# A change to a kernel

A Trainium2 kernel in raw Bass. Each change is traced through the code before it is run; then its result is given, and at the end why.

## The inputs

From the reference program:

~~~python
kernel_name = 'mk_macaron_d2_jaxref_r8_8c9dd1'
~~~

The reference program's inputs, by name, type and shape:

~~~text
L0_attn_x: float32 [4, 512, 128]
L0_attn_W_qkv: float32 [128, 3072]
L0_attn_RF: float32 [16, 64, 64]
L0_attn_W_out: float32 [1024, 128]
L0_attn_b_out: float32 [128]
L0_ffn_w_gate: float32 [16, 128]
L0_ffn_w1_e: float32 [16, 64, 128]
L0_ffn_w3_e: float32 [16, 64, 128]
L0_ffn_w2_e: float32 [16, 128, 64]
L0_ffn_w1_s: float32 [128, 128]
L0_ffn_w3_s: float32 [128, 128]
L0_ffn_w2_s: float32 [128, 128]
L1_attn_w_qkv: float32 [128, 3072]
L1_attn_w_o: float32 [1024, 128]
L1_attn_log_p: float32 [16, 1, 1]
L1_attn_log_a: float32 [16, 1, 1]
L1_attn_w1: float32 [32, 32]
L1_attn_b1: float32 [32]
L1_attn_w2: float32 [32, 16]
L1_attn_b2: float32 [16]
L1_ffn_Wg: float32 [128, 512]
L1_ffn_bg: float32 [512]
L1_ffn_Wu: float32 [128, 512]
L1_ffn_bu: float32 [512]
L1_ffn_Wd: float32 [512, 128]
L1_ffn_bd: float32 [128]
L1_ffn_Wq: float32 [128, 512]
L1_ffn_keys: float32 [4, 64, 2, 64]
L1_ffn_down_embed: float32 [512, 128]
L1_ffn_up_embed: float32 [512, 128]
~~~

## The kernel

This version passes the check below. Parts that the changes do not touch are left out, as marked.

~~~python
from contextlib import ExitStack
from concourse import bass, mybir
F32 = mybir.dt.float32
F16 = mybir.dt.float16
BF16 = mybir.dt.bfloat16
ALU = mybir.AluOpType
ACT = mybir.ActivationFunctionType
AX_X = mybir.AxisListType.X
EPS = 1e-5
FFN0A, ATT0, FFN0B, FFN1A, ATT1, FFN1B = range(6)
def x_count(stage, c):
    if stage < ATT1:
        return 4 * stage + c + 1
    return 16 + 4 * (c + 1) if stage == ATT1 else 32 + c + 1
class Steps:
    def __init__(self, e, sem):
        self.e, self.sem, self.n = e, sem, 0
    def done(self, ins):
        ins.then_inc(self.sem, 1)
        self.n += 1
    def now(self):
        self.e.wait_ge(self.sem, self.n)
class Beside:
    def __init__(self):
        self.waiting, self.finished = [], set()
    def add(self, key, work):
        self.waiting.append((key, work))
    def tick(self, n=1):
        for _ in range(n):
            if self.waiting:
                key, work = self.waiting[0]
                if next(work, key) is key:
                    self.waiting.pop(0)
                    self.finished.add(key)
    def through(self, key):
        while key not in self.finished:
            self.tick()
def weave(main, side, ratio):
    debt = 0
    for _ in main:
        debt += ratio
        while debt >= 1:
            debt -= 1
            next(side, None)
    for _ in side:
        pass
def build(nc, t, out):
    with ExitStack() as ctx:
        def sb(name, shape, dt=F32):
            return ctx.enter_context(nc.sbuf_tensor(name, shape, dt))
        PS = [ctx.enter_context(nc.psum_tensor(f"ps{i}", [128, 512], F32)) for i in range(8)]
        S = {n: ctx.enter_context(nc.semaphore(n)) for n in (
            "l_x0 l_x1 l_x2 l_x3 l_id l_w13 l_cst l_w2 l_a0 l_f1 l_a1 l_dst l_wa l_park l_back l_out "
            "dve_step act_step "
            "ones gate_hi gate_lo w13_hi w13_lo sel fold fold_hi fold_lo whi wlo "
            "x var std xn xnT xth xtl gate sig spl splT ct "
            "g0 u0 c0 silu0 y0 h0 down0 "
            "zero kvm kvh kvl qm pq outer kvb kvbT kvt kwm kw nm nspl nsplT nct dm div res "
            "tab_a tab_v tab_m tab_h kn_a kn "
            "rk rkc dd mx e8 xe ex msk scl msk3 wg sum bk pt g1 u1 s1 h1 down1 "
            "qkm rope ropesum qh ql vx vm vh vl sc bias cut_h cut_d cut_p turn turned hidden gelu mixed refined masked "
            "neg exp halfT half_h half_l pv normed product"
        ).split()}
        x = sb("x", [128, 16, 128])
        xth = sb("xth", [128, 2048], F16)
        xtl = sb("xtl", [128, 2048], F16)
        idf = sb("idf", [128, 128])
        idb = sb("idb", [128, 128], BF16)
        ones = sb("ones", [128, 128])
        tri = sb("tri", [128, 4, 4])
        small = sb("small", [128, 1024])
        park = sb("park", [128, 4096])
        def half(a, n):
            return park[:, a:a + n // 2].bitcast(F16)
        wgu_h, wgu_l = half(0, 1024), half(512, 1024)
        wk_h, wk_l = half(1024, 512), half(1280, 512)
        de_h, de_l = half(1536, 512), half(1792, 512)
        wdue = park[:, 2048:3072].rearrange("p (b n) -> p b n", b=8)
        parked = nc.dram_tensor("parked", (128, 3072), F32, kind="Internal").ap()
        bgu = sb("bgu", [128, 8])
        rows = sb("rows", [1, 256])
        wa_h, wa_l = sb("wa_h", [128, 5120], F16), sb("wa_l", [128, 5120], F16)
        wo_h, wo_l = sb("wo_h", [128, 1024], F16), sb("wo_l", [128, 1024], F16)
        cs = sb("cs", [128, 2, 512])
        ws_h, ws_l = sb("ws_h", [128, 128], F16), sb("ws_l", [128, 128], F16)
        idh = sb("idh", [128, 128], F16)
        w2b = sb("w2b", [128, 64])
        b1c = sb("b1c", [128, 1])
        b2r = sb("b2r", [128, 1])
        ct_h, ct_l = sb("ct_h", [128, 640], F16), sb("ct_l", [128, 640], F16)
        pa = sb("pa", [128, 4])
        pab = sb("pab", [128, 2, 16])
# ... lines 93 to 96 left out
        def r0(n, dt=F32):
            nonlocal o
            w = n if dt == F32 else n // 2
            v = reg0[:, o:o + w]
            o += w
            return v if dt == F32 else v.bitcast(dt)
# ... lines 103 to 112 left out
        NW = 24608
        work = sb("work", [128, NW])
        def wk(a, n, dt=F32):
            assert a + n <= NW
            v = work[:, a:a + n]
            return v if dt == F32 else v.bitcast(dt)
# ... lines 119 to 132 left out
        HALVES = [(wv_h, wv_l, s_wv), (wgu_h, wgu_l, s_gu), (de_h, de_l, s_de)]
        HALVES += [(wa_h[:, 1024 * i:1024 * i + 1024], wa_l[:, 1024 * i:1024 * i + 1024], s_wa[i]) for i in range(5)]
        HALVES += [(wo_h[:, :], wo_l[:, :], s_wo)]
        FOLDS = [(wq_h, wq_l, s_qk, 0, s_rf, 0), (wq_h, wq_l, s_qk, 4, s_rf, 4), (wkr_h, wkr_l, s_qk, 8, s_rf, 0),
# ... lines 137 to 142 left out
        XH = [park[:, 3072 + 512 * i:3584 + 512 * i].rearrange("p (t d) -> p t d", t=4) for i in range(2)]
        G = wk(24024, 400)
# ... lines 145 to 155 left out
        def ln_bank(L, c):
            return PS[6] if (L == 0 and c == 0) or L == 5 else PS[7]
        def ln_slot(L, c):
            return XH[1] if L == 5 else XH[c % 2]
        def routed(L):
            return L in (0, 2)
        def route_index(L, c):
            return (0 if L == 0 else 4) + c
        H = [wk(4608 * i, 4608).rearrange("p (b n) -> p b n", b=9) for i in range(2)]
        SG0 = [wk(9216 + 512 * i, 512) for i in range(3)]
        HU = [wk(10752 + 512 * i, 512) for i in range(3)]
        PKH, PKL = (wk(2048 * i, 2048, F16).rearrange("p (t n) -> p t n", t=4) for i in range(2))
        VH, VL = (wk(4096 + 2064 * i, 2064, F16).rearrange("p (t b n) -> p t b n", t=4, b=8) for i in range(2))
        KVB = wk(12320, 1024).rearrange("p (b n) -> p b n", b=8)
        KS = wk(13344, 16).rearrange("p (b n) -> p b n", b=8)
        NR = wk(13360, 64).rearrange("p (t e) -> p t e", t=4)
        NRf = wk(13360, 64)
        PQS = [wk(a, 4096).rearrange("p (b n) -> p b n", b=8) for a in (8224, 16496)]
        KVT = wk(13424, 1024).rearrange("p (b n) -> p b n", b=8)
        KWS = [wk(14448 + 1024 * i, 1024).rearrange("p (b n) -> p b n", b=8) for i in range(2)]
        OUTER = ((4, (0, 1, 2)), (5, (3, 4, 5)), (6, (6, 7)))
        PT = wk(0, 8192).rearrange("p (b n) -> p b n", b=4)
        HF = wk(8192, 4096).rearrange("p (b n) -> p b n", b=8)
        SG1 = [wk(12288 + 512 * i, 512) for i in range(2)]
        SM = [wk(13312 + 512 * i, 512) for i in range(2)]
        DD = [wk(14336, 2048), wk(16384, 2048), scr[:, 0:2048]]
        EE = [wk(18432 + 512 * i, 512) for i in range(8)]
        TK = [wk(22528 + 416 * i, 416) for i in range(3)]
        FA = wk(0, 8192)
        QH, QL, KH, KL = (wk(8192 + 2048 * i, 2048, F16).rearrange("p (b n) -> p b n", b=8) for i in range(4))
        vx = scr[:, :].bitcast(F16).rearrange("p (i s h d) -> p i s h d", i=2, s=2, h=16)
        VX = [(vx[:, i, 0], vx[:, i, 1]) for i in range(2)]
        VX += [tuple(wk(16384 + 1040 * i + 520 * j, 520, F16).rearrange("p (h d) -> p h d", h=16) for j in range(2))
               for i in range(2)]
        TB = [wk(18464 + 256 * i, 256, F16) for i in range(4)]
        HL = [v.rearrange("p (g s n) -> p g s n", g=8, s=2)
              for v in (wk(19488, 512, F16), wk(20000, 512, F16), half(3072, 1024))]
        GB = [wk(20512 + 512 * i, 512) for i in range(4)]
        PB = [park[:, 512 * i:512 * i + 512] for i in range(4)]
        TP = [wk(22560, 512, F16), half(2048, 1024), half(2560, 1024)]
        mxc = wk(23072, 256).rearrange("p (h q) -> p h q", h=16)
        OO = wk(23584, 1024)
        dummy = small[:, 864:865]
        mx = small[:, 832:848]
# ... lines 200 to 397 left out
        def split_thrice(e, dv, src, c, sem):
            r = slice(4 * c, 4 * c + 4)
            dv.done(e.tensor_copy(spl[:, r, 0, :], src))
            dv.now()
            dv.done(e.tensor_tensor(rem[:, r, :], src, spl[:, r, 0, :], ALU.subtract))
            dv.now()
            dv.done(e.tensor_copy(spl[:, r, 1, :], rem[:, r, :]))
            dv.now()
            e.tensor_tensor(spl[:, r, 2, :], rem[:, r, :], spl[:, r, 1, :], ALU.subtract).then_inc(sem, 1)
# ... lines 407 to 436 left out
        def folds_vector(e):
            for f, (hi, lo, left, a, right, b) in enumerate(FOLDS):
                e.wait_ge(S["fold_hi"], f + 1)
                q = 512 * (f % 2)
                e.tensor_tensor(lo[:, q:q + 512], PS[7][:, :], hi[:, q:q + 512], ALU.subtract).then_inc(S["fold_lo"], 1)
                yield
            for _ in range(3):
                yield
# ... lines 445 to 502 left out
        def ffn0_tensor(e, r, beside, follow):
            for c in range(5):
                weave(ffn0_up_tensor(e, r, c, beside) if c < 4 else [],
                      ffn0_down_tensor(e, r, c - 1, beside, follow) if c > 0 else iter(()), 0.6)
# ... lines 507 to 523 left out
            def residual(c):
                e.wait_ge(S["down0"], 4 * r + c + 1)
                xv = x[:, 4 * c:4 * c + 4, :].rearrange("p t d -> p (t d)")
                e.scalar_tensor_tensor(out=xv, in0=PS[6][:, :], scalar=0.5, in1=xv, op0=ALU.mult,
                                       op1=ALU.add).then_inc(S["x"], 1)
                beside.add(("ln", follow, c), ln_vector(e, dv, follow, c))
# ... lines 530 to 620 left out
        def att0_fold_tensor(e, c):
            for q in range(2):
                e.wait_ge(S["kvb"], 3 * c + 2 + q)
                for n in range(4):
                    i = e.transpose(PS[5 + q][:, 128 * n:128 * n + 128], KVB[:, 4 * q + n, :], idf[:, :])
                i.then_inc(S["kvbT"], 1)
            for q in range(2):
                e.wait_ge(S["kvt"], 2 * c + q + 1)
                for n in range(4):
                    p = 4 * q + n
                    i = e.matmul(PS[5 + q][:, 128 * n:128 * n + 128], KVT[:, p, :], wout[:, p, :], start=True, stop=True)
                i.then_inc(S["kwm"], 1)
        def att0_normalizers_tensor(e, c, beside):
            PQ = PQS[c % 2]
# ... lines 635 to 666 left out
        def att0_result_tensor(e, c, beside):
            PQ, KW = PQS[c % 2], KWS[c % 2]
# ... lines 669 to 685 left out
        def att0_tensor(e, beside):
            none = iter(())
            for c in range(5):
                new, old = c < 4, c > 0
                weave(att0_keys_tensor(e, c, beside) if new else [],
                      att0_normalizers_tensor(e, c - 1, beside) if old else none, 1)
                weave(att0_outer_tensor(e, c) if new else [], att0_divided_tensor(e, c - 1, beside) if old else none, 1)
                weave(att0_queries_tensor(e, c, beside) if new else [],
                      att0_result_tensor(e, c - 1, beside) if old else none, 1.4)
                if new:
                    att0_fold_tensor(e, c)
# ... lines 697 to 739 left out
        def att0_vector(e, dv, beside):
# ... lines 741 to 745 left out
            def normalized(c):
                e.wait_ge(S["nm"], c + 1)
                dv.done(e.tensor_scalar(NRf, PS[6][:, 0:64], 1e-6, None, ALU.add))
                dv.now()
                dv.done(e.reciprocal(NRf, NRf))
                dv.now()
                split_thrice(e, dv, NR, c, S["nspl"])
            def divided(c, p):
                if p == 0:
                    e.wait_ge(S["nsplT"], c + 1)
                    e.tensor_copy(ctb[:, 512 * c:512 * c + 512], PS[5][0:48, 0:256].bitcast(BF16)).then_inc(S["nct"], 1)
                e.wait_ge(S["dm"], 8 * c + p + 1)
                PQ = PQS[c % 2]
                e.tensor_tensor(PQ[:, p, :], PQ[:, p, :], PS[p % 4][:, :], ALU.mult).then_inc(S["div"], 1)
                if c == 3:
                    beside.tick(1)
# ... lines 762 to 809 left out
        def tables_scalar(e):
# ... lines 811 to 815 left out
            e.activation(pa[:, 0:2], pa[:, 0:2], ACT.Ln, bias=1.0)
            e.activation(pab[:, :, :], pab[:, :, :], ACT.Ln, bias=1.0).then_inc(S["tab_a"], 1)
            e.wait_ge(S["tab_a"], 1)
            e.activation(kt, kt, ACT.Ln, scale=pa[:, 1:2], bias=1.0).then_inc(S["tab_a"], 1)
            e.activation(ws_h[:, :], w1d, ACT.Copy).then_inc(S["tab_a"], 1)
            for i, (b, r) in enumerate(((4, slice(0, 512)), (6, slice(512, 640)))):
                e.wait_ge(S["tab_m"], i + 1)
                e.activation(ct_h[:, r], PS[b][:, 0:r.stop - r.start], ACT.Copy).then_inc(S["tab_h"], 1)
            e.wait_ge(S["down0"], 8)
            for h in range(16):
                e.activation(kn[:, h, :], dn, ACT.Ln, scale=pab[:, 1, h:h + 1], bias=1.0).then_inc(S["kn_a"], 1)
        def tables_vector(e, dv):
            e.wait_ge(S["tab_a"], 1)
# ... lines 829 to 842 left out
        def tables_tensor(e):
            e.wait_ge(S["tab_v"], 2)
            e.wait_ge(S["x"], x_count(FFN0B, 3))
            for b, r in ((4, slice(0, 512)), (6, slice(512, 640))):
                e.matmul(PS[b][:, 0:r.stop - r.start], w1k[0:64, :], kt[0:64, r], start=True,
                         stop=True).then_inc(S["tab_m"], 1)
            e.matmul(PS[5][:, 0:1], w1d[64:128, :], b2r[64:128, :], start=True, stop=True).then_inc(S["tab_m"], 1)
        def tables_gpsimd(e):
            e.wait_ge(S["tab_v"], 1)
            for h in range(16):
                e.wait_ge(S["kn_a"], h + 1)
                e.tensor_scalar(kn[:, h, :], kn[:, h, :], pab[:, 0, h:h + 1], b2b[:, h:h + 1], ALU.mult,
                                ALU.add).then_inc(S["kn"], 1)
        def ffn1_stage(r):
            return (FFN1A, 3) if r == 0 else (FFN1B, 5)
# ... lines 858 to 876 left out
            def back(i):
                n = 16 * r + i
                e.wait_ge(S["sum"], n + 1)
                if n >= 2:
                    e.wait_ge(S["pt"], n - 1)
                for q in range(4):
                    j = e.transpose(PS[2 + i % 2][:, 128 * q:128 * q + 128], EE[4 * i % 8][:, 128 * q:128 * q + 128],
                                    idf[:, :])
                j.then_inc(S["bk"], 1)
# ... lines 886 to 942 left out
        def ffn1_scalar(e, r, beside, follow):
            stage, L = ffn1_stage(r)
            def rank(i):
                n = 16 * r + i
                beside.through(("ln", L, i // 4))
                e.wait_ge(S["rk"], n + 1)
                if n >= 2:
                    e.wait_ge(S["mx"], n - 1)
                    e.wait_ge(S["dd"], 4 * (n - 1))
                e.activation(SM[i % 2], PS[4][:, :], ACT.Copy).then_inc(S["rkc"], 1)
            def exps(i):
# ... lines 954 to 958 left out
                for h in range(4):
# ... lines 960 to 964 left out
                    e.activation(EE[(4 * i + h) % 8], dd[:, 512 * h:512 * h + 512], ACT.Exp,
                                 bias=nm[:, h:h + 1]).then_inc(S["ex"], 1)
            def scaled(i):
                n = 16 * r + i
                rz = TK[i % 3][:, 392:396]
                for k, h in enumerate((0, 2)):
                    ee = EE[(4 * i + h) % 8]
                    e.wait_ge(S["msk"], 2 * n + k + 1)
                    e.activation(ee, ee, ACT.Copy, scale=rz[:, h:h + 1]).then_inc(S["scl"], 1)
            def back(i):
                n = 16 * r + i
                e.wait_ge(S["bk"], n + 1)
                e.activation(PT[:, :, 128 * i:128 * i + 128], PS[2 + i % 2][:, :].rearrange("p (b n) -> p b n", b=4),
                             ACT.Copy).then_inc(S["pt"], 1)
            def up(c):
                for b in range(8):
                    z = 8 * (4 * r + c) + b
                    if b == 4:
                        back(4 * c + 3)
                    e.wait_ge(S["g1"], z + 1)
                    if z >= 2:
                        e.wait_ge(S["h1"], z - 1)
                    if b < 4:
                        e.activation(SG1[b % 2], PS[b % 2][:, :], ACT.Silu, bias=bgu[:, b:b + 1]).then_inc(S["s1"], 1)
                    else:
                        e.activation(SG1[b % 2], PS[b % 2][:, :], ACT.Silu).then_inc(S["s1"], 1)
# ... lines 991 to 1081 left out
            def down(c):
                e.wait_ge(S["down1"], 4 * r + c + 1)
                xv = x[:, 4 * c:4 * c + 4, :].rearrange("p t d -> p (t d)")
                e.scalar_tensor_tensor(out=xv, in0=PS[4][:, :], scalar=0.5, in1=xv, op0=ALU.mult,
                                       op1=ALU.add).then_inc(S["x"], 1)
                if follow is not None:
                    beside.add(("ln", follow, c), ln_vector(e, dv, follow, c))
# ... lines 1089 to 1116 left out
            def summed(i):
                n = 16 * r + i
                e.wait_ge(S["wg"], n + 1)
                a, b = EE[4 * i % 8], EE[(4 * i + 2) % 8]
                e.tensor_tensor(a, a, b, ALU.add).then_inc(S["sum"], 1)
# ... lines 1122 to 1126 left out
        def unit(u):
            c, it = u // 4, u % 4
            return c, it, 128 * it, 128 * (it + 1)
        def order_of(u):
            nq = 4 * (u % 4 + 1)
            return list(range(nq - 4, nq)) + list(range(nq - 4))
        def steps_of(u):
            return [(q, k) for q in order_of(u) for k in range(2)]
        BLOCK0 = [sum(4 * (v % 4 + 1) for v in range(u)) for u in range(17)]
        STEP0 = [2 * b for b in BLOCK0]
        TURN_BANK, HALF_BANK = {}, {}
        count = 0
        for u in range(16):
            for n in range(8 * (u % 4 + 1)):
                TURN_BANK[STEP0[u] + n] = 2 + count % 2
                count += 1
                if n == 1 and u > 0:
                    HALF_BANK[18 * u - 1] = 2 + count % 2
                    count += 1
            for h in range(17):
                HALF_BANK[18 * u + h] = 2 + count % 2
                count += 1
        HALF_BANK[18 * 16 - 1] = 2 + count % 2
        SCORE_BANKS, PV_BANKS = (4, 0, 1), (6, 7, 5)
        def qk_place(c, j, used):
            if c == 0:
                ring = PB + GB
                return j % 2, 4 + j % 2, ring[2 * j % 8], ring[(2 * j + 1) % 8]
            return 6, 7, PB[used % 4], PB[(used + 1) % 4]
        def pb_window(u):
            return 16 * u + 32 * ((u + 1) // 4 if u < 15 else 3)
        bank_free = {}
        def att1_ln_bank_free(e, c):
            e.wait_ge(*bank_free[6])
            bank_free[6] = (S["xtl"], 20 + c + 1)
        def att1_tensor(e, beside):
# ... lines 1163 to 1165 left out
            e.wait_ge(S["wlo"], 9)
            def take(b, sem, value):
                if b in bank_free:
                    e.wait_ge(*bank_free[b])
                bank_free[b] = (sem, value)
                return PS[b]
            def proj_t(o_, n, c, sem):
                s_ = slice(512 * c, 512 * c + 512)
                e.matmul(o_, wa_h[:, n:n + 128], xth[:, s_], start=True, stop=False)
                e.matmul(o_, wa_h[:, n:n + 128], xtl[:, s_], start=False, stop=False)
                e.matmul(o_, wa_l[:, n:n + 128], xth[:, s_], start=False, stop=True).then_inc(sem, 1)
            def project_qk(c, j):
                J = 16 * c + j
                n = 128 * (j // 2) + 2048 * (j % 2)
                b0, b1, _, _ = qk_place(c, j, 0)
                proj_t(take(b0, S["rope"], 2 * J + 1)[:, :], n, c, S["qkm"])
                proj_t(take(b1, S["rope"], 2 * J + 2)[:, :], n + 1024, c, S["qkm"])
            def project_v(c):
                for j in range(4):
                    s_ = slice(128 * (4 * c + j), 128 * (4 * c + j) + 128)
                    for n in range(2):
                        o_ = take(n, S["vl"], 8 * c + 2 * j + n + 1)[:, :]
                        w = slice(4096 + 512 * n, 4608 + 512 * n)
                        e.matmul(o_, xth[:, s_], wa_h[:, w], start=True, stop=False)
                        e.matmul(o_, xth[:, s_], wa_l[:, w], start=False, stop=False)
                        e.matmul(o_, xtl[:, s_], wa_h[:, w], start=False, stop=True).then_inc(S["vm"], 1)
            def score(u, h):
                c, it, i0, J = unit(u)
                if it == 0 and h == 0:
                    e.wait_ge(S["ql"], 16 * c + 16)
                o_ = take(SCORE_BANKS[(16 * u + h) % 3], S["bias"], 16 * u + h + 1)[:, 0:J]
                r = slice(64 * (h % 2), 64 * (h % 2) + 64)
                qh, ql, kh, kl = (QH[r, h // 2, i0:i0 + 128], QL[r, h // 2, i0:i0 + 128], KH[r, h // 2, 0:J],
                                  KL[r, h // 2, 0:J])
                e.matmul(o_, ql, kh, start=True, stop=False)
                e.matmul(o_, qh, kh, start=False, stop=False)
                e.matmul(o_, qh, kl, start=False, stop=True).then_inc(S["sc"], 1)
            def turn(u, n):
                T, B = STEP0[u] + n, BLOCK0[u] + n // 2
                if n == 0:
                    e.wait_ge(S["cut_d"], u + 1)
                elif n % 2 == 0:
                    e.wait_ge(S["cut_p"], B - u)
                v = take(TURN_BANK[T], S["turned"], T + 1)[:, 0:256].bitcast(F16)
                for g in range(4):
                    w = 128 * (3 - g)
                    i = e.transpose(v[:, w:w + 128], HL[B % 3][:, 4 * (n % 2) + g].rearrange("p s n -> p (s n)"), idh[:, :])
                i.then_inc(S["turn"], 1)
            def sliding(tab, n):
                v = tab[:, n:n + 128]
                return bass.AP(v.tensor, v.offset, [[640, 128], [4, 4], [1, 128]])
            def hidden_and_mix(u, nh, nm):
                steps = steps_of(u)
                if nh is not None:
                    q, k = steps[nh]
                    T = STEP0[u] + nh
                    bk = take(4 + T % 2, S["gelu"], T + 1)
                    o4 = bk[:, :].rearrange("p (g n) -> p g n", g=4)
                    n = 128 + 128 * (u % 4) - 32 * q - 16 * k - 12
                if nm is not None:
                    M = STEP0[u] + nm
                    if nm % 2 == 0:
                        take(M // 2 % 2, S["refined"], M // 2 + 1)
                    wb = PS[M // 2 % 2]
                for g in range(4):
                    if nh is not None:
                        if g < 2:
                            e.matmul(o4, idh[:, :], sliding((ct_h, ct_l)[g], n), start=g == 0, stop=False)
                        else:
                            if g == 2:
                                e.wait_ge(S["turned"], T + 1)
                            i = e.matmul(bk[:, :], (ws_h, ws_l)[g - 2][:, :], TB[T % 4], start=False, stop=g == 3)
                            if g == 3:
                                i.then_inc(S["hidden"], 1)
                    if nm is not None:
                        if g == 0:
                            e.wait_ge(S["gelu"], M + 1)
                        w, f = 256 * (nm % 2) + 64 * g, 128 * (3 - g)
                        i = e.matmul(wb[:, w:w + 64], GB[M % 4][:, f:f + 128], w2b[:, :], start=True, stop=True)
                        if g == 3:
                            i.then_inc(S["mixed"], 1)
            def output_turned(u, q):
                n = 18 * u + 16 + q
                bk = take(HALF_BANK[n], S["half_l"], n + 1)
                e.wait_ge(S["normed"], 4 * u + 2 + 2 * q)
                for i in range(4):
                    w = 512 * q + 128 * i
                    j = e.transpose(bk[:, 128 * i:128 * i + 128], OO[:, w:w + 128], idf[:, :])
                j.then_inc(S["halfT"], 1)
            def product(u):
                c, it, i0, J = unit(u)
                o_ = take(7, S["x"], 16 + u + 1)[:, 0:128]
                e.wait_ge(S["half_l"], 18 * u + 18)
                for q in range(2):
# ... lines 1260 to 1268 left out
            def between(u):
                if u > 0:
                    output_turned(u - 1, 1)
                    yield
                if u % 4 == 3 and u < 15:
                    for j in range(16):
                        project_qk(u // 4 + 1, j)
                        yield
                        yield
            def mlp(u, more):
                n_steps = 8 * (u % 4 + 1)
                for n in range(n_steps + 3):
                    if n < n_steps:
                        turn(u, n)
                    hidden_and_mix(u, n - 1 if 1 <= n <= n_steps else None, n - 3 if n >= 3 else None)
                    beside.tick(1)
                    if n >= 1:
                        next(more, None)
            def window(u):
                c, it, i0, J = unit(u)
                if u < 15:
                    score(u + 1, 0)
                if u > 0:
                    product(u - 1)
                for k in range(1, 18):
                    if k <= 16:
                        n = 18 * u + k - 1
                        bk = take(HALF_BANK[n], S["half_l"], n + 1)
                        e.wait_ge(S["exp"], 16 * u + k)
                        pb = PB[(pb_window(u) + k - 1) % 4]
# ... lines 1299 to 1306 left out
                    if k >= 2:
                        h = k - 2
                        b = PV_BANKS[(4 * u + h // 4) % 3]
                        if h % 4 == 0:
                            take(b, S["normed"], 4 * u + h // 4 + 1)
                        if h == 0 and it == 0:
                            e.wait_ge(S["vl"], 8 * c + 8)
                        e.wait_ge(S["half_l"], 18 * u + h + 1)
                        o_ = PS[b][:, 65 * (h % 4):65 * (h % 4) + 65]
                        tb = TP[h % 3]
                        for jt in range(it + 1):
                            n = 128 * jt
                            vh, vl = VX[jt][0][:, h, :], VX[jt][1][:, h, :]
                            e.matmul(o_, tb[:, 512 + n:640 + n], vh, start=jt == 0, stop=False)
                            e.matmul(o_, tb[:, n:n + 128], vh, start=False, stop=False)
# ... lines 1322 to 1335 left out
        def att1_scalar(e, beside):
            beside.through(("ln", 4, 3))
            pb_done = {}
            def project_qk(c, j):
                J = 16 * c + j
                used = pb_window(4 * c - 1) - 32 + 2 * j if c else 0
                _, _, ra, rb = qk_place(c, j, used)
                p, hi = j // 2, (QH, KH)[j % 2]
                e.wait_ge(S["ropesum"], J + 1)
                if c and j == 0:
                    e.wait_ge(S["sc"], 64 * c)
                e.activation(hi[:, p, :], ra, ACT.Copy).then_inc(S["qh"], 1)
                if c:
                    pb_done[used % 4] = (S["ql"], J + 1)
                    pb_done[(used + 1) % 4] = None
            def project_v(c):
                for j in range(4):
                    for n in range(2):
                        e.wait_ge(S["vm"], 8 * c + 2 * j + n + 1)
                        if c == j == n == 0:
                            e.wait_ge(S["vx"], 1)
                        v = PS[n][:, :].rearrange("p (h d) -> p h d", h=8)
                        e.activation(VX[j][0][:, 8 * n:8 * n + 8, 0:64], v, ACT.Copy).then_inc(S["vh"], 1)
            def cut(u, m):
                B = BLOCK0[u] + m
                q = order_of(u)[m]
                v = FA[:, 512 * q:512 * q + 512].rearrange("p (g n) -> p g n", g=8)
                if m == 0:
                    e.wait_ge(S["bias"], 16 * u + 16)
                if B >= 3:
                    e.wait_ge(S["turn"], 2 * (B - 3) + 2)
                e.activation(HL[B % 3][:, :, 0, :], v, ACT.Copy).then_inc(S["cut_h"], 1)
            def halves(n, J):
                u, h = n // 18, n % 18
                e.wait_ge(S["halfT"], n + 1)
                if h in (1, 2) and u > 0:
                    e.wait_ge(S["product"], u)
                elif n >= 3:
                    e.wait_ge(S["pv"], 16 * u + h - 2 if h else 16 * u)
                e.activation(TP[n % 3][:, 0:J], PS[HALF_BANK[n]][:, 0:J], ACT.Copy).then_inc(S["half_h"], 1)
            def between(u):
                if u > 0:
                    halves(18 * u - 1, 512)
                    yield
                if u % 4 == 3 and u < 15:
                    for j in range(16):
                        project_qk(u // 4 + 1, j)
                        yield
                        yield
            def mlp(u, more):
                n_steps = 8 * (u % 4 + 1)
                cut(u, 0)
                cut(u, 1)
                e.activation(small[:, 865:866], dummy, ACT.Gelu)
                for n in range(n_steps + 3):
                    if n < n_steps and n % 2 == 0 and n // 2 + 2 < n_steps // 2:
                        cut(u, n // 2 + 2)
                    if 1 <= n <= n_steps:
                        T = STEP0[u] + n - 1
                        e.wait_ge(S["hidden"], T + 1)
                        if T >= 4:
                            e.wait_ge(S["mixed"], T - 3)
                        e.activation(GB[T % 4], PS[4 + T % 2][:, :], ACT.Gelu, bias=b1c[:, 0:1]).then_inc(S["gelu"], 1)
                    beside.tick(1)
                    if n >= 1:
                        next(more, None)
                e.activation(small[:, 865:866], dummy, ACT.Exp)
            def window(u):
# ... lines 1404 to 1406 left out
                F = FA[:, 0:16 * J].rearrange("p (a h b) -> p a h b", h=16, b=4)
                for k in range(18):
                    if k < 16:
# ... lines 1410 to 1415 left out
                        e.activation(PB[s_][:, 0:J].rearrange("p (a b) -> p a b", b=4), F[:, 0:J // 4, k, :], ACT.Exp,
                                     bias=mx[:, k:k + 1]).then_inc(S["exp"], 1)
                    if 1 <= k <= 16:
                        halves(18 * u + k - 1, J)
                    if k == 17:
                        halves(18 * u + 16, 512)
            e.wait_ge(S["vx"], 1)
            for j in range(16):
                project_qk(0, j)
# ... lines 1425 to 1434 left out
        def att1_vector(e, dv, beside):
# ... lines 1436 to 1439 left out
            for v in VX:
                e.memset(v[0][:, :, 64:65], 1.0)
                i = e.memset(v[1][:, :, 64:65], 0.0)
            i.then_inc(S["vx"], 1)
            e.wait_ge(S["l_park"], 16)
            pb_done = {}
            def project_qk(c, j):
                J = 16 * c + j
                used = pb_window(4 * c - 1) - 32 + 2 * j if c else 0
                b0, b1, ra, rb = qk_place(c, j, used)
                e.wait_ge(S["qkm"], 2 * J + 1)
                if c and pb_done.get(used % 4):
                    e.wait_ge(*pb_done[used % 4])
                if c == 0 and j >= 4:
                    e.wait_ge(S["ql"], j - 3)
                e.tensor_tensor(ra, PS[b0][:, :], cs[:, 0, :], ALU.mult).then_inc(S["rope"], 1)
                e.wait_ge(S["qkm"], 2 * J + 2)
                if c and pb_done.get((used + 1) % 4):
                    e.wait_ge(*pb_done[(used + 1) % 4])
                e.tensor_tensor(rb, PS[b1][:, :], cs[:, 1, :], ALU.mult).then_inc(S["rope"], 1)
                if c == 0:
                    e.wait_ge(S["rope"], 2 * J + 2)
                    e.tensor_tensor(ra, ra, rb, ALU.add).then_inc(S["ropesum"], 1)
                else:
                    pb_done[used % 4] = (S["ql"], J + 1)
                    pb_done[(used + 1) % 4] = (S["ropesum"], J + 1)
            def project_v(c):
                for j in range(4):
                    for n in range(2):
                        e.wait_ge(S["vh"], 8 * c + 2 * j + n + 1)
                        v = PS[n][:, :].rearrange("p (h d) -> p h d", h=8)
                        hi, lo = (y[:, 8 * n:8 * n + 8, 0:64] for y in VX[j])
                        e.tensor_tensor(lo, v, hi, ALU.subtract).then_inc(S["vl"], 1)
            def add_bias(u, h):
                c, it, i0, J = unit(u)
                F = FA[:, 0:16 * J].rearrange("p (a h b) -> p a h b", h=16, b=4)
                e.wait_ge(S["sc"], 16 * u + h + 1)
                if u > 0:
                    e.wait_ge(S["exp"], 16 * (u - 1) + h + 1)
                bk = PS[SCORE_BANKS[(16 * u + h) % 3]]
                e.scalar_tensor_tensor(out=F[:, 0:J // 4, h, :], in0=bk[:, 0:J].rearrange("p (a b) -> p a b", b=4),
                                       scalar=0.125, in1=kn[:, h, 512 - J:512].rearrange("p (a b) -> p a b", b=4),
                                       op0=ALU.mult, op1=ALU.add).then_inc(S["bias"], 1)
            def halves(n, J):
                e.wait_ge(S["half_h"], n + 1)
                tb, bk = TP[n % 3], PS[HALF_BANK[n]]
                e.tensor_tensor(tb[:, 512:512 + J], bk[:, 0:J], tb[:, 0:J], ALU.subtract).then_inc(S["half_l"], 1)
            def residual(u):
                c, it, i0, J = unit(u)
                e.wait_ge(S["product"], u + 1)
                xv = x[:, 4 * c + it, :]
                e.tensor_tensor(xv, PS[7][:, 0:128], xv, ALU.add).then_inc(S["x"], 1)
                if it == 3:
                    beside.add(("ln", 5, c), ln_vector(e, dv, 5, c))
            def between(u):
                if u > 0:
                    halves(18 * u - 1, 512)
                    yield
                if u % 4 == 3 and u < 15:
                    for j in range(16):
                        project_qk(u // 4 + 1, j)
                        yield
                        yield
            def peak(u, m):
                q = order_of(u)[m]
                v = FA[:, 512 * q:512 * q + 512].rearrange("p (a h b) -> p a h b", h=16, b=4)
                if m < 4:
                    e.wait_ge(S["masked"], 4 * u + m + 1)
                else:
                    e.wait_ge(S["refined"], BLOCK0[u] + m + 1)
                dv.done(e.tensor_reduce(mxc[:, :, q], v.rearrange("p a h b -> p h a b"), mybir.AxisListType.XY, ALU.max))
            def mlp(u, more):
                nq = 4 * (u % 4 + 1)
                n_steps = 2 * nq
                B = BLOCK0[u]
                q0 = order_of(u)[0]
                v = FA[:, 512 * q0:512 * q0 + 512].rearrange("p (g n) -> p g n", g=8)
                e.wait_ge(S["cut_h"], B + 1)
                hl = HL[B % 3]
                e.tensor_tensor(hl[:, :, 1, :], v, hl[:, :, 0, :], ALU.subtract).then_inc(S["cut_d"], 1)
                late = 0
                for n in range(n_steps + 3):
                    if n < n_steps:
                        T = STEP0[u] + n
                        e.wait_ge(S["turn"], T + 1)
                        if T >= 4:
                            e.wait_ge(S["hidden"], T - 3)
                        e.tensor_copy(TB[T % 4], PS[TURN_BANK[T]][:, 0:256].bitcast(F16)).then_inc(S["turned"], 1)
                    beside.tick(1)
                    if n >= 1:
                        next(more, None)
                    if n >= 3 and n % 2 == 0:
                        m = (n - 3) // 2
                        q = order_of(u)[m]
                        fv = FA[:, 512 * q:512 * q + 512]
                        e.wait_ge(S["mixed"], STEP0[u] + n - 2)
                        e.tensor_tensor(fv, fv, PS[(B + m) % 2][:, :], ALU.add).then_inc(S["refined"], 1)
                        while m + 1 - late > (2 if m < 4 else 1):
                            peak(u, late)
                            late += 1
                while late < nq:
                    peak(u, late)
                    late += 1
# ... lines 1543 to 1589 left out
        def att1_gpsimd(e):
            def project_qk(c, j):
                J = 16 * c + j
                used = pb_window(4 * c - 1) - 32 + 2 * j if c else 0
                _, _, ra, rb = qk_place(c, j, used)
                p, hi, lo = j // 2, (QH, KH)[j % 2], (QL, KL)[j % 2]
                if c:
                    e.wait_ge(S["rope"], 2 * J + 2)
                    e.tensor_tensor(ra, ra, rb, ALU.add).then_inc(S["ropesum"], 1)
                e.wait_ge(S["qh"], J + 1)
                e.tensor_tensor(lo[:, p, :], ra, hi[:, p, :], ALU.subtract).then_inc(S["ql"], 1)
            def cut(u, m):
                B = BLOCK0[u] + m
                q = order_of(u)[m]
                v = FA[:, 512 * q:512 * q + 512].rearrange("p (g n) -> p g n", g=8)
                hl = HL[B % 3]
                e.wait_ge(S["cut_h"], B + 1)
                e.tensor_tensor(hl[:, :, 1, :], v, hl[:, :, 0, :], ALU.subtract).then_inc(S["cut_p"], 1)
            def between(u):
                if u > 0:
                    yield
                if u % 4 == 3 and u < 15:
                    for j in range(16):
                        project_qk(u // 4 + 1, j)
                        yield
                        yield
            def mask(u, m):
                q = order_of(u)[m]
                v = FA[:, 512 * q:512 * q + 512].rearrange("p (a h b) -> p a h b", h=16, b=4)
                e.wait_ge(S["refined"], BLOCK0[u] + m + 1)
                e.affine_select(out=v, in_=v, compare_op=ALU.is_ge, fill=-3.0e38, base=-(32 * q - 128 * (u % 4)),
                                pattern=[[-4, 8], [0, 16], [-1, 4]], channel_multiplier=1).then_inc(S["masked"], 1)
            for j in range(16):
                project_qk(0, j)
# ... lines 1624 to 1636 left out
        def _(e):
# ... lines 1638 to 1668 left out
            e.dma_start(w1k[0:64, :], t["w1k"]).then_inc(S["l_dst"], 16)
            e.wait_ge(S["fold_lo"], 5)
            e.wait_ge(S["wlo"], 3)
            for i in range(5):
                e.dma_start(s_wa[i], t["wa"][:, 1024 * i:1024 * i + 1024]).then_inc(S["l_wa"], 16)
            e.dma_start(s_wo, t["wo"]).then_inc(S["l_wa"], 16)
            e.wait_ge(S["l_f1"], 112)
            e.dma_start(parked, park[:, 0:3072]).then_inc(S["l_park"], 16)
            e.wait_ge(S["l_park"], 16)
            e.wait_ge(S["product"], 16)
            e.dma_start(park[:, 0:3072], parked).then_inc(S["l_back"], 16)
            od = out.rearrange("b (q p) d -> p (b q) d", p=128)
            for c in range(4):
                e.wait_ge(S["x"], x_count(FFN1B, c))
                e.dma_start(od[:, 4 * c:4 * c + 4, :], x[:, 4 * c:4 * c + 4, :]).then_inc(S["l_out"], 16)
            e.wait_ge(S["l_out"], 64)
        @block.tensor
        def _(e):
            beside = Beside()
# ... lines 1688 to 1754 left out
        def _(e):
            for i, (hi, lo, src) in enumerate(HALVES):
                e.wait_ge(S["whi"], i + 1)
                e.tensor_tensor(lo, src, hi, ALU.subtract).then_inc(S["wlo"], 1)
            tables_gpsimd(e)
            ffn1_gpsimd(e, 0)
            att1_gpsimd(e)
            ffn1_gpsimd(e, 1)
def _layout(i):
# ... lines 1764 to 1772 left out
    def pairs(a):
        b = np.zeros((a.shape[0] // 2, 128, 128), f4)
        b[:, :64, :64] = a[0::2]
        b[:, 64:, 64:] = a[1::2]
        return b.transpose(1, 0, 2)
# ... lines 1778 to 1789 left out
    w = g["L1_attn_w_qkv"]
    def turned(a):
        return a.reshape(128, 16, 2, 32)[:, :, ::-1].reshape(128, 1024)
    t["wa"] = np.concatenate([w[:, :1024], turned(w[:, :1024]), w[:, 1024:2048], turned(w[:, 1024:2048]),
                              w[:, 2048:]], axis=1)
    t["wo"] = g["L1_attn_w_o"].reshape(8, 128, 128).transpose(1, 0, 2).reshape(128, 1024)
    def spaced(a):
        b = np.zeros((a.shape[0], 4, a.shape[1], 4), f4)
        for j in range(4):
            b[:, j, :, j] = a
        return b.reshape(a.shape[0] * 4, a.shape[1] * 4)
# ... lines 1801 to 1806 left out
    t["b2b"] = np.tile(g["L1_attn_b2"][None], (128, 1))
    lp, la = g["L1_attn_log_p"].reshape(16), g["L1_attn_log_a"].reshape(16)
    t["lp_c"] = np.tile(np.repeat(lp, 4), 2)[:, None]
    t["la_c"] = np.tile(np.repeat(la, 4), 2)[:, None]
    t["pab"] = np.tile(np.stack([lp, la])[None], (128, 1, 1))
# ... lines 1812 to 1815 left out
    t["c_tri"] = np.tile((q[None, :] < q[:, None]).astype(f4)[None], (128, 1, 1))
# ... lines 1817 to 1820 left out
    t["c_rope"] = np.stack([np.tile(np.cos(emb).astype(f4).T, (2, 1)),
                            np.tile((np.sin(emb).astype(f4) * sign).T, (2, 1))], axis=1)
# ... lines 1823 to 1826 left out
def kernel(**inputs):
# ... lines 1828 to 1833 left out
    for name, a in _layout(inputs).items():
        arrays[f"in_{name}_dram"] = a
        t[name] = nc.dram_tensor(f"in_{name}_dram", a.shape, _mybir.dt.from_np(a.dtype), kind="ExternalInput").ap()
    o = nc.dram_tensor("out_0_dram", (4, 512, 128), _mybir.dt.float32, kind="ExternalOutput").ap()
# ... lines 1838 to 1841 left out
~~~

## The check

Each version is built for the chip and then run in the instruction-level simulator with its race detector on. The run must end, and the outputs must be finite and agree with the reference within bounds. A version can fail by a data race, a semaphore race, a deadlock, NaN or inf, wrong values, a read of memory that it has not written, or a refusal by the build. The simulator fills memory that was never written with NaN and refuses most reads of bytes that still belong to an earlier tile. The race detector takes semaphore waits and drains, with what follows from them, as order. Queue order serves between TensorE's matmuls and transposes, except in the row-tile case below; on another engine it does not order a compute instruction's write after an earlier compute instruction's read, whatever the distance. It also counts as data races, when nothing orders them, two engines on one PSUM bank and 32-partition quadrant, reads included; two matmuls from different row tiles of one tiling mode into one bank and quadrant; and two Pool instructions in which different Q7 cores both read or both write the same 16 partitions, the cores being counted from each operand's start partition. A wait on an engine's compute instruction covers its earlier compute instructions. Most reads of SBUF or PSUM bytes last written under another tensor's name are refused, padding included.

## Change 1, to the kernel above

~~~diff
--- before.py
+++ after.py
@@ -58,7 +58,7 @@
             "zero kvm kvh kvl qm pq outer kvb kvbT kvt kwm kw nm nspl nsplT nct dm div res "
             "tab_a tab_v tab_m tab_h kn_a kn "
             "rk rkc dd mx e8 xe ex msk scl msk3 wg sum bk pt g1 u1 s1 h1 down1 "
-            "qkm rope ropesum qh ql vx vm vh vl sc bias cut_h cut_d cut_p turn turned hidden gelu mixed refined masked "
+            "qkm rope ropesum qh ql vx vm vh vl sc bias cut_h cut_d cut_p turned hidden gelu mixed refined masked "
             "neg exp halfT half_h half_l pv normed product"
         ).split()}
         x = sb("x", [128, 16, 128])
@@ -187,7 +187,7 @@
         VX = [(vx[:, i, 0], vx[:, i, 1]) for i in range(2)]
         VX += [tuple(wk(16384 + 1040 * i + 520 * j, 520, F16).rearrange("p (h d) -> p h d", h=16) for j in range(2))
                for i in range(2)]
-        TB = [wk(18464 + 256 * i, 256, F16) for i in range(4)]
+        TB = [wk(18464 + 512 * i, 512, F16).rearrange("p (g n) -> p g n", g=8) for i in range(2)]
         HL = [v.rearrange("p (g s n) -> p g s n", g=8, s=2)
               for v in (wk(19488, 512, F16), wk(20000, 512, F16), half(3072, 1024))]
         GB = [wk(20512 + 512 * i, 512) for i in range(4)]
@@ -1134,19 +1134,7 @@
             return [(q, k) for q in order_of(u) for k in range(2)]
         BLOCK0 = [sum(4 * (v % 4 + 1) for v in range(u)) for u in range(17)]
         STEP0 = [2 * b for b in BLOCK0]
-        TURN_BANK, HALF_BANK = {}, {}
-        count = 0
-        for u in range(16):
-            for n in range(8 * (u % 4 + 1)):
-                TURN_BANK[STEP0[u] + n] = 2 + count % 2
-                count += 1
-                if n == 1 and u > 0:
-                    HALF_BANK[18 * u - 1] = 2 + count % 2
-                    count += 1
-            for h in range(17):
-                HALF_BANK[18 * u + h] = 2 + count % 2
-                count += 1
-        HALF_BANK[18 * 16 - 1] = 2 + count % 2
+        HALF_BANK = [2 + n % 2 for n in range(18 * 16)]
         SCORE_BANKS, PV_BANKS = (4, 0, 1), (6, 7, 5)
         def qk_place(c, j, used):
             if c == 0:
@@ -1200,17 +1188,6 @@
                 e.matmul(o_, ql, kh, start=True, stop=False)
                 e.matmul(o_, qh, kh, start=False, stop=False)
                 e.matmul(o_, qh, kl, start=False, stop=True).then_inc(S["sc"], 1)
-            def turn(u, n):
-                T, B = STEP0[u] + n, BLOCK0[u] + n // 2
-                if n == 0:
-                    e.wait_ge(S["cut_d"], u + 1)
-                elif n % 2 == 0:
-                    e.wait_ge(S["cut_p"], B - u)
-                v = take(TURN_BANK[T], S["turned"], T + 1)[:, 0:256].bitcast(F16)
-                for g in range(4):
-                    w = 128 * (3 - g)
-                    i = e.transpose(v[:, w:w + 128], HL[B % 3][:, 4 * (n % 2) + g].rearrange("p s n -> p (s n)"), idh[:, :])
-                i.then_inc(S["turn"], 1)
             def sliding(tab, n):
                 v = tab[:, n:n + 128]
                 return bass.AP(v.tensor, v.offset, [[640, 128], [4, 4], [1, 128]])
@@ -1232,9 +1209,11 @@
                         if g < 2:
                             e.matmul(o4, idh[:, :], sliding((ct_h, ct_l)[g], n), start=g == 0, stop=False)
                         else:
-                            if g == 2:
-                                e.wait_ge(S["turned"], T + 1)
-                            i = e.matmul(bk[:, :], (ws_h, ws_l)[g - 2][:, :], TB[T % 4], start=False, stop=g == 3)
+                            B = T // 2
+                            if g == 2 and k == 0:
+                                e.wait_ge(S["turned"], 16 * (B + 1))
+                            i = e.matmul(bk[:, :], (ws_h, ws_l)[g - 2][:, :], TB[B % 2][:, 4 - 4 * k:8 - 4 * k, :],
+                                         start=False, stop=g == 3)
                             if g == 3:
                                 i.then_inc(S["hidden"], 1)
                     if nm is not None:
@@ -1278,8 +1257,6 @@
             def mlp(u, more):
                 n_steps = 8 * (u % 4 + 1)
                 for n in range(n_steps + 3):
-                    if n < n_steps:
-                        turn(u, n)
                     hidden_and_mix(u, n - 1 if 1 <= n <= n_steps else None, n - 3 if n >= 3 else None)
                     beside.tick(1)
                     if n >= 1:
@@ -1363,7 +1340,7 @@
                 if m == 0:
                     e.wait_ge(S["bias"], 16 * u + 16)
                 if B >= 3:
-                    e.wait_ge(S["turn"], 2 * (B - 3) + 2)
+                    e.wait_ge(S["turned"], 16 * (B - 2))
                 e.activation(HL[B % 3][:, :, 0, :], v, ACT.Copy).then_inc(S["cut_h"], 1)
             def halves(n, J):
                 u, h = n // 18, n % 18
@@ -1519,12 +1496,6 @@
                 e.tensor_tensor(hl[:, :, 1, :], v, hl[:, :, 0, :], ALU.subtract).then_inc(S["cut_d"], 1)
                 late = 0
                 for n in range(n_steps + 3):
-                    if n < n_steps:
-                        T = STEP0[u] + n
-                        e.wait_ge(S["turn"], T + 1)
-                        if T >= 4:
-                            e.wait_ge(S["hidden"], T - 3)
-                        e.tensor_copy(TB[T % 4], PS[TURN_BANK[T]][:, 0:256].bitcast(F16)).then_inc(S["turned"], 1)
                     beside.tick(1)
                     if n >= 1:
                         next(more, None)
@@ -1675,6 +1646,18 @@
             e.wait_ge(S["l_f1"], 112)
             e.dma_start(parked, park[:, 0:3072]).then_inc(S["l_park"], 16)
             e.wait_ge(S["l_park"], 16)
+            for u in range(16):
+                for m in range(4 * (u % 4 + 1)):
+                    B = BLOCK0[u] + m
+                    if m == 0:
+                        e.wait_ge(S["cut_d"], u + 1)
+                    else:
+                        e.wait_ge(S["cut_p"], B - u)
+                    if B >= 2:
+                        e.wait_ge(S["hidden"], 2 * (B - 1))
+                    v = TB[B % 2][:, 7, :]
+                    e.dma_start_transpose(bass.AP(v.tensor, v.offset, [v.ap[0], [-128, 8], [1, 128]]),
+                                          HL[B % 3].rearrange("p g s n -> p (g s n)")).then_inc(S["turned"], 16)
             e.wait_ge(S["product"], 16)
             e.dma_start(park[:, 0:3072], parked).then_inc(S["l_back"], 16)
             od = out.rearrange("b (q p) d -> p (b q) d", p=128)
~~~

### Trace

1. The diff, in order.
 - Semaphore list: `turn` goes; `turned` stays.
 - `TB`: four `[128,512]` F16 tiles become two `[128,8,128]` F16 tiles, both over work words 18464 to 19488.
 - `TURN_BANK` goes; `HALF_BANK` becomes `2 + n % 2` for n = 0..287 (PSUM banks 2 and 3).
 - Tensor `turn(u, n)` goes, with its `cut_d`/`cut_p` waits and its `take`.
 - `hidden_and_mix`: waits on `turned` at `16 * (B + 1)` and reads `TB[B % 2][:, 4 - 4 * k:8 - 4 * k, :]`.
 - Tensor `mlp`: the `turn` call goes.
 - Scalar `cut`: waits `turned >= 16 * (B - 2)` in place of `turn`.
 - Vector `mlp`: the `TB` copy goes, with its `turn` and `hidden` waits.
 - Sync queue: 160 `dma_start_transpose` calls from `HL[B % 3]` to `TB[B % 2]`, each adding 16 to `turned`.

2. Shapes and space. An `HL` tile is 8·2·64 = 1024 F16 elements, or 512 words. `TB[0]` covers words 18464..18975 and `TB[1]` covers 18976..19487; `HL[0]` starts at 19488. The footprint is unchanged and does not touch `HL`.

3. Does the reversed output give the old order? The old code sent source block 4k+g to slot 3-g of step k. The new destination starts at slot 7 with step -128, so block j lands in slot 7-j. For k=0, block g lands in slot 7-g, and the read of slots 4..8 sees it at 3-g. For k=1, block 4+g lands in slot 3-g, and the read is 0..4. Both halves agree with the old order.

4. Is the transpose legal? It is issued on the sync queue, the dtype is 2 bytes, there are 128 partitions, and the destination is SBUF. The byte offset 18464·4 = 73856 is a multiple of 32, and so is the slot offset 7·256. These meet the transpose constraints that the Trainium skill gives for DMA. All transposes come from one issuing engine, so the warning about two transposing streams does not apply. How the builder treats the negative step in the hand-built pattern is not settled by the printed lines.

5. Banks 2 and 3. `turn` no longer uses them, so `take(HALF_BANK[n], S["half_l"], n + 1)` makes each use of a bank wait for the vector read two entries earlier. Window heads n=0,1 use banks 2,3. n=17, taken by `output_turned(0, 1)`, uses 3, after n=15. n=18 uses 2, after n=16. The last, n=287, uses 3. Scalar and vector look up the same list. The alternation closes.

6. WAR on `TB`. Before DMA B the sync queue runs `e.wait_ge(S["hidden"], 2 * (B - 1))`. For B=2 that is 2, the two steps of block 0, which read `TB[0]`. For B=159 it is 316, the steps of blocks 0 to 157. The readers of the slot have finished.

7. RAW on `HL`. For m=0 the queue waits `cut_d >= u + 1`. For the others it waits `cut_p >= B - u`: u=0, m=1 gives 1; u=1, m=0 has B=4; u=1, m=1 has B=5 and waits for 4, after the three of unit 0 plus one. The cut instructions themselves wait for `cut_h`, so both halves are written. This closes.

8. Could it deadlock? At scalar n=2 of unit 1 (B0=4), `cut(u, 3)` has B=7 and waits for `turned` 80, so DMAs 0..4. DMA 4 needs `hidden` 6, which unit 0 passes. At unit 3, n=10, B0=12: the cut has m=7, B=19, and waits for DMAs up to 16, whose newest needs `hidden` 30, step 5 of that unit (STEP0=24). Scalar has then issued the gelus of steps 0..8, so the accumulator banks are free. No cycle shows; the hidden part of `att1_gpsimd` cannot be checked.

9. Can two transposes be in flight on `turned` at once? DMA 0 waits for `cut_d >= 1`. DMA 1 waits for `cut_p >= 1` only; `if B >= 2` skips the hidden wait. Scalar issues `cut(0, 0)` and `cut(0, 1)` together, so vector and gpsimd may finish their cuts close together. Nothing makes the sync queue wait for DMA 0 to land before issuing DMA 1.

10. Later trips. DMA 2 waits for `hidden >= 2`, which implies DMA 0 was consumed, but says nothing of DMA 1. DMA 81 waits for `hidden >= 160`, covering blocks 0..79; DMA 80 may still be in flight. Each adjacent pair can overlap, both adding to the one semaphore.

11. What do the waits mean then? Tensor waits `turned >= 16` for block 0, while DMAs 0 and 1 may both be adding. The Trainium skill on DMA says each of up to 16 engines posts its own +1, that completion is not FIFO per issuing engine, and that with two DMAs in flight on one semaphore a threshold can be met by the later DMA's early increments. So 16 may be reached by, say, 12 increments of DMA 0 and 4 of DMA 1. The tensor wait at `16 * (B + 1)` is exposed the same way for a middle block such as B=80: 1296 can be met partly by DMA 81.

12. Scalar's `turned >= 16 * (B - 2)` before overwriting `HL[B % 3]` is exposed too: at B=3 the value 16 should mean that DMA 0 has read `HL[0]`, but DMA 1's increments can supply part of it. The sync queue being in issue order does not help, since the skill denies that two DMAs through the same engine are ordered on completion.

13. Does any other line close it? The `hidden` wait trails by one block too many to serialize adjacent DMAs; the `cut_p` chain concerns source production, and the scalar `turned` wait reaches three blocks back. In the earlier printed sync code `l_park` is waited at 16 before the later program goes on, and `l_out` is waited for its total of 64, both thresholds needing every issued increment. The new waits are intermediate thresholds with another DMA outstanding.

14. Weighing. The data layout, PSUM rotation, slot reuse and progress all check out. The fault is the shared semaphore: waits on `turned` can be met by increments of different in-flight transposes, from block 0 on. Data races on `TB` and `HL` would follow from it, but the ambiguous wait comes first. The builder's view of the reversed pattern is a lesser risk. The forecast is a semaphore race.

Verdict before the run: it fails with a semaphore race (chance of passing: 17 in 100).

### Result

The version failed with a semaphore race.

~~~text
SemaphoreRace: PE (I-3876) waits for semaphore $206 turned >= 16, which can be met by SP (I-97) (incremented it to 16) and also by SP (I-99) (incremented it to 32): on hardware the wait may pass after either.
~~~

## Trying a fix

Steps 9 to 11 found this. PE's `turned >= 16` is block 0's wait; SP I-97 is transpose 0 and I-99 transpose 1, issued with nothing ordering it after I-97's increment. Waiting on the sync queue before every later issue mends the PE and scalar thresholds together.

~~~diff
--- before.py
+++ after.py
@@ -1656,4 +1656,6 @@
                     if B >= 2:
                         e.wait_ge(S["hidden"], 2 * (B - 1))
+                    if B >= 1:
+                        e.wait_ge(S["turned"], 16 * B)
                     v = TB[B % 2][:, 7, :]
                     e.dma_start_transpose(bass.AP(v.tensor, v.offset, [v.ap[0], [-128, 8], [1, 128]]),
~~~

Transpose B is issued only once `turned` has reached 16 * B, so its increments follow all those counted by any wait at 16 * B or less. That covers PE and scalar alike. The new wait needs only earlier transposes, so it adds no cycle, and no space. What remains is whatever the race hid: how the transpose treats the step of -128 and its blocks, and the left-out Pool code. Chance of passing: 82 in 100.

The patched version passed the check.

The run confirms the forecast: no deadlock, and the step of -128 gives right values in the simulator; the patched version was not run on a chip. The patch cures the fault but adds more order than needed. It gives up the overlap of adjacent transposes inside a unit, which the two `TB` slots allow and which one semaphore per slot would keep. The `cut_d`, `cut_p` and `hidden` waits still order sources and slot reuse.

## Why change 1 failed

The deciding rule comes from the Trainium skill's page on DMA: two in-flight DMAs on one semaphore can fill each other's count. Before the change, PE transposes incremented `turn` and vector copies incremented `turned`, each by 1 and each from one engine's queue, so a count named its instruction. A run on a chip could go wrong too: the page reports stale data from such sharing on trn2, and here stale `TB` or an early `HL` overwrite could follow.

The trace in hindsight. The forecast of the failure was right. Steps 9 and 11 decided it.

Step 8 is false in "At unit 3, n=10, B0=12": `BLOCK0` is 0, 4, 12, 24, so B0=12 and STEP0=24 belong to unit 2.

Step 10 is false in "Each adjacent pair can overlap": scalar's gelus of unit 0 wait for `hidden` 8, hence DMA 3, before its `cut(1, 0)` lets DMA 4 go. Pairs across a unit boundary are ordered; pairs inside a unit can overlap.

Step 8 left the left-out `att1_gpsimd` lines unchecked. The pass of the patched version settles that deadlock doubt for it, and step 4's builder doubt over the reversed pattern, which it keeps.

To carry over. When several DMAs are counted on one semaphore and something waits for a count between them, check whether the next DMA can be issued before the previous one has landed; if so, an intermediate threshold does not identify which one finished.
